# A change to a kernel

A Trainium2 kernel in raw Bass. Each change is traced through the code before it is run; then its result is given, and at the end why.

## The inputs

From the reference program:

~~~python
kernel_name = 'mk_gps_d1_gnn_r8_932bf4'
~~~

The reference program's inputs, by name, type and shape:

~~~text
x: float32 [6250, 256]
src: int32 [106250]
dst: int32 [106250]
edge_weight: float32 [106250]
L0_gnn_W1: float32 [256, 256]
L0_gnn_b1: float32 [256]
L0_gnn_W2: float32 [256, 256]
L0_gnn_b2: float32 [256]
L0_mix_Wqkv: float32 [256, 768]
L0_mix_Wout: float32 [256, 256]
L0_mix_gamma: float32 [256]
L0_ffn_Wr: float32 [256, 8]
L0_ffn_br: float32 [8]
L0_ffn_ln_g: float32 [8, 256]
L0_ffn_ln_b: float32 [8, 256]
L0_ffn_W1: float32 [8, 256, 1024]
L0_ffn_b1: float32 [8, 1024]
L0_ffn_W2: float32 [8, 1024, 256]
L0_ffn_b2: float32 [8, 256]
~~~

## The kernel

This version passes the check below. Parts that the changes do not touch are left out, as marked.

~~~python
import concourse.bass as bass
from concourse import mybir
from contextlib import ExitStack
F32 = mybir.dt.float32
F16 = mybir.dt.float16
I32 = mybir.dt.int32
U32 = mybir.dt.uint32
ALU = mybir.AluOpType
ACT = mybir.ActivationFunctionType
X = mybir.AxisListType.X
P = 128
N = 6250
D = 256
# ... lines 14 to 20 stand in the diff
PER_IT = 2 * HALF
EIT = -(-E // (P * PER_IT))
ET = EIT * PER_IT
EB = -(-ET // P)
GROUP = 4
W = 64
# ... lines 27 to 50 stand in the diff
                            gnn_W1, gnn_b1, gnn_W2, gnn_b2, Wqkv, Wout, gamma, Wr, br, out)
        with ExitStack() as part:
            experts(nc, part, banks, base, pid, ident, padrow, slots, ln_g, ln_b, ffn_W1, ffn_b1, ffn_W2, ffn_b2, out)
class Chain:
    def __init__(self, eng, sem, start=0):
        self.eng, self.sem, self.start, self.n = eng, sem, start, 0
    def did(self, ins):
        ins.then_inc(self.sem, 1)
        self.n += 1
    def settle(self):
        self.eng.wait_ge(self.sem, self.start + self.n)
# ... lines 62 to 64 left out
def nodes_and_edges(nc, part, banks, base, pid, ident, padrow, xn_table, slots, x, src, dst, edge_weight,
                    gnn_W1, gnn_b1, gnn_W2, gnn_b2, Wqkv, Wout, gamma, Wr, br, out):
    def sb(name, shape, dt=F32):
        return part.enter_context(nc.sbuf_tensor(name, shape, dt))
    def sem(name):
        return part.enter_context(nc.semaphore(name))
# ... lines 71 to 90 left out
    ends = sb("edge_ends", [P, 3, EB])
# ... lines 92 to 108 left out
    iota = sb("iota", [P, P])
# ... lines 110 to 113 left out
    zeros = sb("zeros", [P, D + KC])
# ... lines 115 to 123 left out
    brow = sb("brow", [1, 2, D])
# ... lines 125 to 131 stand in the diff
    xn_in = sb("xn_in", [P, D])
# ... lines 133 to 144 left out
    mv = sb("mv", [P, 3, 2])
# ... lines 146 to 148 left out
    rs = sb("rs", [P, 4])
# ... lines 150 to 152 left out
    x2n = sb("x2n", [P, D])
    x2T = sb("x2T", [P, KC, P])
    row = sb("row", [P, ROW])
    lg = sb("lg", [P, NEXP])
    top = sb("top", [P, NEXP])
    topi = sb("topi", [P, NEXP], U32)
    topf = sb("topf", [P, 2])
# ... lines 160 to 167 left out
    psT = banks[2]
# ... lines 169 to 175 left out
    s_const = sem("s_const")
# ... lines 177 to 203 left out
    s_got = [[sem(f"s_got{h}_{k}") for k in range(HALF)] for h in range(2)]
    s_mult = sem("s_mult")
    s_acc = sem("s_acc")
# ... lines 207 to 213 stand in the diff
    s_ckd = sem("s_ckd")
# ... lines 215 to 224 left out
    s_g = sem("s_g")
# ... lines 226 to 236 left out
    s_out = sem("s_out")
# ... lines 238 to 246 left out
    s_sc = [sem(f"s_sc{k}") for k in range(2)]
# ... lines 248 to 256 left out
    def _(sp):
# ... lines 258 to 264 left out
        sp.wait_ge(s_const, 3)
        sp.dma_start(xall[0:LAST, FULL, :], x[FULL * P:N, :]).then_inc(s_x[6], 16)
        with sp.Fori(0, 6) as g:
            for h in range(2):
                sp.wait_ge(s_xs, 2 * g + h + 1)
                sp.dma_start(xn_table[bass.ds((2 * g + h) * 4 * P, 4 * P), :].rearrange("(t p) d -> p t d", p=P),
                             xs[:, h, :, :]).then_inc(s_tab[h], 16)
                sp.wait_ge(s_tab[h], 16 * g + 16)
                sp.sem_inc(s_stored, 1)
# ... lines 274 to 280 stand in the diff
            sp.wait_ge(s_cT, t + 1)
            sp.dma_start(xin[0:rows, b, :], xn_table[bass.ds(t * P, rows), :]).then_inc(s_cl[b], 16)
        def xn_load(t):
            rows = rows_of(t)
            sp.wait_ge(s_nT, t + 1)
            sp.dma_start(xn_in[0:rows, :], xn_table[bass.ds(t * P, rows), :]).then_inc(s_nl, 16)
        def x_load(t):
            rows = rows_of(t)
            sp.wait_ge(s_x2free, t + 1)
            sp.dma_start(x_in[0:rows, :], x[bass.ds(t * P, rows), :]).then_inc(s_nlx, 16)
        def node_store(t):
            rows = rows_of(t)
# ... lines 293 to 300 stand in the diff
        with sp.Fori(0, FULL - 1) as t:
# ... lines 302 to 308 left out
        sp.wait_ge(s_out, 16 * NT + 16)
    @block.gpsimd
    def _(pool):
        def diagonal(buf, op, fill, pattern, mult, base_=0):
            return pool.affine_select(out=buf, in_=buf, compare_op=op, fill=fill, base=base_, pattern=pattern,
                                      channel_multiplier=mult)
        pool.memset(ident[:, :], 0.0).then_inc(s_gp, 1)
# ... lines 316 to 320 left out
        pool.iota(iota8[:, :], pattern=[[1, NEXP]], base=0, channel_multiplier=0,
                  allow_small_or_imprecise_dtypes=True).then_inc(s_gp, 1)
        pool.iota(base[:, :], pattern=[[CAP, NEXP]], base=0, channel_multiplier=0,
# ... lines 324 to 330 stand in the diff
                  allow_small_or_imprecise_dtypes=True).then_inc(s_gp, 1)
        pool.wait_ge(s_gp, 10)
        diagonal(ident[:, :], ALU.not_equal, 1.0, [[-1, P]], 1).then_inc(s_gp, 1)
        diagonal(tri[:, :], ALU.is_gt, 0.0, [[1, P]], -1).then_inc(s_gp, 1)
        view = first4[:, :].rearrange("p (g r) -> p g r", r=GROUP)
# ... lines 336 to 343 stand in the diff
        with pool.If(bad):
            with pool.Fori(0, ET) as t:
                pool.wait_ge(s_gi, t + 1)
                pool.sem_inc(s_hold, 1)
                pool.indirect_dma_start(out=got[0][:, 0, :], out_offset=None, in_=xn_table[:, :],
                                        in_offset=bass.IndirectOffsetOnAxis(ap=gidx[:, 0:1], axis=0)).then_inc(s_gg, 16)
        def gathers(i, h):
            pool.wait_ge(s_idx, 2 * i + h + 1)
            pool.sem_inc(s_hold, 1)
            for k in range(HALF):
                pool.indirect_dma_start(out=got[h][:, k, :], out_offset=None, in_=xn_table[:, :],
                                        in_offset=bass.IndirectOffsetOnAxis(ap=idx[h][:, k:k + 1], axis=0)
                                        ).then_inc(s_got[h][k], 16)
        def scatters(t):
            rows = rows_of(t)
            pool.wait_ge(s_slot, t + 2)
            pool.sem_inc(s_hold, 1)
            for k in range(2):
                pool.indirect_dma_start(out=slots[:, :], out_offset=bass.IndirectOffsetOnAxis(ap=slot[0:rows, k:k + 1], axis=0),
                                        in_=row[0:rows, :], in_offset=None).then_inc(s_sc[k], 16)
# ... lines 364 to 376 left out
    def _(act):
# ... lines 378 to 409 left out
        for c in range(KC):
            last = act.activation(xsT[:, 0, c, 0:P], banks[c][:, 0:P], ACT.Copy)
        last.then_inc(s_xsT, 1)
        for m, wt in enumerate((w1T, w2T)):
            act.wait_ge(s_wt, m + 1)
# ... lines 415 to 421 stand in the diff
        def context_exp(t, h):
# ... lines 423 to 436 left out
        def node(n, m):
# ... lines 438 to 455 left out
            for k in range(3):
                act.wait_ge(s_v, 3 * n + k + 1)
                act.activation(sd[r, k + 1:k + 2], mv[r, k, 1:2], ACT.Sqrt, bias=eps[r, 0:1]).then_inc(s_sd, 1)
                if k == 1:
                    act.wait_ge(s_x2T, n + 1)
                    act.activation(x2T[:, :, 0:rows], banks[7][:, 0:256].rearrange("p (c n) -> p c n", c=KC)[:, :, 0:rows],
                                   ACT.Copy).then_inc(s_x2Tc, 1)
# ... lines 463 to 472 left out
    def _(dve):
# ... lines 474 to 476 left out
        dve.memset(xall[:, FULL, :], 0.0).then_inc(s_const, 1)
# ... lines 478 to 485 stand in the diff
        LB = ET - (EB - 1) * P
# ... lines 487 to 501 left out
        dve.reduce_max(badc[:, :], ends[:, :, :].rearrange("p k b -> p (k b)"), axis=X).then_inc(s_bad, 1)
# ... lines 503 to 589 left out
        GPH = HALF // GROUP
# ... lines 591 to 595 left out
        def hots(i, h, ks=range(HALF)):
# ... lines 597 to 603 left out
        def adds(i, h):
            dve.wait_ge(s_mult, 2 * i + h + 1)
            stage(i + 1, h)
            if h == 0:
                dve.load(d0, dst0[0:1, bass.ds(i * 2 * GPH, 2 * GPH)])
            for g in range(GPH):
                dve.wait_ge(s_acc, 2 * GPH + (2 * i + h) * GPH + g)
                first = dve.snap(d0[h * GPH + g], min_val=0, max_val=N - 1)
                view = acc[:, :, bass.ds(first, W)]
                dve.tensor_tensor(view, view, psE[h][:, g * KC * W:(g + 1) * KC * W].rearrange("p (c w) -> p c w", c=KC),
                                  ALU.add).then_inc(s_acc, 1)
# ... lines 615 to 617 left out
        def keys_values(t, h):
# ... lines 619 to 621 left out
            dve.tensor_tensor(ek[r, h, :], psKV[h][r, 0:D], kmaxb[r, :], ALU.subtract)
            dve.tensor_scalar(v[r, h, :], psKV[h][r, D:2 * D], 0.0, None, op0=ALU.add).then_inc(s_ckd, 1)
# ... lines 624 to 632 stand in the diff
        with dve.Fori(0, CTX_IT - 1) as i:
# ... lines 634 to 639 left out
        def node_front(n, i):
# ... lines 641 to 644 left out
            dve.wait_ge(s_acc, 2 * GPH + 2 * GPH * (EIT if i is None else i))
            dve.scalar_tensor_tensor(out=sT[:, :, 0:rows], in0=nT[:, :, 0:rows], scalar=1.0,
                                     in1=acc[:, :, bass.ds(n * P, rows)], op0=ALU.add, op1=ALU.mult).then_inc(s_sT, 1)
# ... lines 648 to 650 left out
            ch.did(dve.reduce_max(hd[r, 0, :], q8, axis=X))
            fill(i, 1, (4,))
# ... lines 653 to 658 stand in the diff
            dve.tensor_tensor(qn8, eq8, hd[r, 2, :].unsqueeze(2).to_broadcast([rows, HEADS, DH]), ALU.mult).then_inc(s_qn, 1)
            dve.wait_ge(s_gr, n + 2)
            dve.scalar_tensor_tensor(out=gl[r, :], in0=gr[r, :], scalar=0.2, in1=gr[r, :], op0=ALU.mult, op1=ALU.max).then_inc(s_lk, 1)
            assert ch.n == FRONT, ch.n
        def node_back(n, i):
# ... lines 664 to 668 left out
            dve.bn_aggr(mv[r, 0, :], bn[r, 0, :]).then_inc(s_v, 1)
# ... lines 670 to 706 left out
            dve.bn_aggr(mv[r, 2, :], bn[r, 2, :]).then_inc(s_v, 1)
            assert ch.n == BACK, ch.n
        def router_top(m, i):
# ... lines 710 to 719 left out
            ch.settle()
            dve.tensor_tensor(gt[r, 0:1], top[r, 1:2], top[r, 0:1], ALU.subtract).then_inc(s_d, 1)
# ... lines 722 to 732 stand in the diff
            ch.settle()
            dve.tensor_tensor(oh[r, 2, :], oh[r, 0, :], oh[r, 1, :], ALU.add).then_inc(s_both, 1)
            fill(i, 1, (3,))
            return ch
# ... lines 737 to 742 stand in the diff
            ch.did(dve.tensor_tensor(rk[r, :], banks[7][r, 264:264 + NEXP], base[r, :], ALU.add))
            ch.settle()
            ch.did(dve.reciprocal(gt[r, 3:4], gt[r, 2:3]))
# ... lines 746 to 759 left out
        def node(i, n, m):
# ... lines 761 to 764 left out
            node_front(n, i)
# ... lines 766 to 775 stand in the diff
        dve.wait_ge(s_cc, NT + 2)
        one(dve.reciprocal(ksum[:, :], psC[:, D:D + KC]))
        one(dve.tensor_scalar(ksum[:, :], ksum[:, :], float(DH) ** -0.5, None, op0=ALU.mult))
# ... lines 779 to 796 left out
    def _(pe):
# ... lines 798 to 804 stand in the diff
        pe.sem_inc(s_stored, 2)
# ... lines 806 to 810 left out
        pe.wait_ge(s_const, 10)
# ... lines 812 to 823 left out
        mm(banks[6][:, 0:P], badc[:, 0:1].to_broadcast([P, P]), ident[:, :], True, True).then_inc(s_badb, 1)
# ... lines 825 to 868 left out
        def edges(i, q):
            h, g = divmod(q, HALF // GROUP)
            if g == 0:
                pe.wait_ge(s_acc, (2 * i + h + 1) * (HALF // GROUP))
                pe.wait_ge(s_hot, 2 * i + h + 1)
            for k in range(g * GROUP, (g + 1) * GROUP):
                pe.wait_ge(s_got[h][k], 16 * i + 16)
                for c in range(KC):
                    last = mm(psE[h][:, (g * KC + c) * W:(g * KC + c + 1) * W], got[h][:, k, c * P:(c + 1) * P],
                              hot[h][:, k, :], g == 0 and k == 0 and c == 0, k == HALF - 1 and c == KC - 1,
                              skip_group_check=True)
            if k == HALF - 1:
                last.then_inc(s_mult, 1)
        def ctx_T(t, b, loads):
            h, rows = b % 2, rows_of(t)
            pe.wait_ge(s_cl[b], 16 * loads)
            pe.wait_ge(s_cx, t + 1)
            for k in range(KC):
                last = pe.transpose(psTc[h][:, k * P:k * P + rows], xin[0:rows, b, k * P:(k + 1) * P], ident[0:rows, 0:rows])
            last.then_inc(s_cT, 1)
# ... lines 889 to 902 left out
            last.then_inc(s_cc, 1)
# ... lines 904 to 912 stand in the diff
        mm(psC[:, 0:D + KC], zeros[:, 0:P], zeros[:, 0:D + KC], True, False, skip_group_check=True)
        ctx_T(0, 0, 1)
        ctx_T(1, 1, 1)
# ... lines 916 to 952 left out
        def node_mix(n):
            rows = rows_of(n)
            pe.wait_ge(s_qTc, n + 1)
            for c in range(KC):
                last = mm(banks[6][0:rows, 0:D], qT[:, c, 0:rows], M[:, c, :], c == 0, c == KC - 1)
            last.then_inc(s_mix, 1)
# ... lines 959 to 970 left out
        def ranks(m):
            rows = rows_of(m)
            pe.wait_ge(s_both, m + 1)
            mm(banks[7][0:rows, 264:264 + NEXP], tri[0:rows, 0:rows], oh[0:rows, 2, :], True, True)
# ... lines 975 to 991 stand in the diff
            node(i, i - (CTX_IT + 1), i - (CTX_IT + 2))
# ... lines 993 to 996 left out
def experts(nc, part, banks, base, pid, ident, padrow, slots, ln_g, ln_b, ffn_W1, ffn_b1, ffn_W2, ffn_b2, out):
    def sb(name, shape, dt=F32):
        return part.enter_context(nc.sbuf_tensor(name, shape, dt))
# ... lines 1000 to 1044 stand in the diff
    s_w1s = sem("f_w1s")
    s_hi = sem("f_hi")
    s_hi2 = sem("f_hi2")
    s_lo = sem("f_lo")
    s_pb = sem("f_pb")
    s_pi = sem("f_pi")
    s_pad = sem("f_pad")
    s_tab = sem("f_tab")
    s_padded = sem("f_padded")
    s_xe = [sem(f"f_xe{h}") for h in range(2)]
    s_hold = sem("f_hold")
    s_T = sem("f_T")
    s_xh = sem("f_xh")
    s_xl = sem("f_xl")
    s_H = sem("f_H")
    s_gelu = sem("f_gelu")
    s_hh = sem("f_hh")
    s_hl = sem("f_hl")
    s_Y = sem("f_Y")
    s_y1 = sem("f_y1")
    s_gt = sem("f_gt")
# ... lines 1066 to 1072 stand in the diff
        sp.dma_start(grow[:, 0, :], ln_g).then_inc(s_b, 16)
        sp.dma_start(grow[:, 1, :], ln_b).then_inc(s_b, 16)
        sp.dma_start(b1raw[:, :], ffn_b1).then_inc(s_b, 16)
        sp.dma_start(b2[:, :], ffn_b2.rearrange("e d -> (e d)").partition_broadcast(P)).then_inc(s_b, 16)
# ... lines 1077 to 1140 stand in the diff
            tile(2 * i + 1, 1)
    @block.vector
    def _(dve):
# ... lines 1144 to 1169 stand in the diff
        ch(dve.tensor_copy(b1[:, :].rearrange("p (e c) -> p e c", c=HC),
                           banks[0][:, 32:96].rearrange("p (c e) -> p e c", c=HC)))
        dve.sem_inc(s_bTc, 1)
# ... lines 1173 to 1246 stand in the diff
                pe.transpose(banks[0][:, (2 * k + c) * NEXP:(2 * k + c + 1) * NEXP], grow[:, k, c * P:(c + 1) * P], ident[0:NEXP, 0:NEXP])
        for c in range(HC):
            last = pe.transpose(banks[0][:, 32 + c * NEXP:32 + (c + 1) * NEXP], b1raw[:, c * P:(c + 1) * P], ident[0:NEXP, 0:NEXP])
# ... lines 1250 to 1259 stand in the diff
        def transposes(j, h, i):
# ... lines 1261 to 1306 stand in the diff
_PAD = {'src': 0, 'dst': N - 1, 'edge_weight': 0}
def kernel(**inputs):
# ... lines 1309 to 1313 left out
    arrays, args = {}, []
    for name in _INS:
        a = _np.ascontiguousarray(inputs[name])
        if name in _PAD:
# ... lines 1318 to 1324 stand in the diff
~~~

## The check

Each version is built for the chip and then run in the instruction-level simulator with its race detector on. The run must end, and the outputs must be finite and agree with the reference within bounds. A version can fail by a data race, a semaphore race, a deadlock, NaN or inf, wrong values, a read of memory that it has not written, or a refusal by the build. The simulator fills memory that was never written with NaN and refuses most reads of bytes that still belong to an earlier tile.

## Change 1, to the kernel above

~~~diff
--- before.py
+++ after.py
@@ -14,7 +14,7 @@
 KC = D // P
 NT = -(-N // P)
 FULL = N // P
-LAG = 8
+LAG = 6
 LAST = N - FULL * P
 E = 106250
 HALF = 8
@@ -27,24 +27,25 @@
 ACCN = NT * P + W
 HEADS = 8
 DH = D // HEADS
-CTX = 4
+CTX = 8
 CTX_IT = FULL // CTX
+XB = 4
 NEXP = 8
 H = 1024
 HC = H // P
-CAP = NT * P + P
+CAP = NT * P + 2 * P
 ROW = D + 4
-SLOT_TILES = 2 * (-(-(2 * N // P + NEXP) // 2))
+PAIRS = 2 * (-(-(2 * N // (2 * P) + NEXP) // 2))
 WSCALE = 64.0
 def program(nc, x, src, dst, edge_weight, gnn_W1, gnn_b1, gnn_W2, gnn_b2, Wqkv, Wout, gamma,
             Wr, br, ln_g, ln_b, ffn_W1, ffn_b1, ffn_W2, ffn_b2, out):
     xn_table = nc.dram_tensor("xn_table", (N, D), F32, kind="Internal").ap()
-    slots = nc.dram_tensor("slots", (NEXP * CAP + P, ROW), F32, kind="Internal").ap()
+    slots = nc.dram_tensor("slots", (NEXP * CAP + 2 * P, ROW), F32, kind="Internal").ap()
     with ExitStack() as ctx:
         base = ctx.enter_context(nc.sbuf_tensor("base", [P, NEXP], F32))
         pid = ctx.enter_context(nc.sbuf_tensor("pid", [P, 1], F32))
         ident = ctx.enter_context(nc.sbuf_tensor("ident", [P, P], F32))
-        padrow = ctx.enter_context(nc.sbuf_tensor("padrow", [P, ROW], F32))
+        padrow = ctx.enter_context(nc.sbuf_tensor("padrow", [P, 2, ROW], F32))
         banks = [ctx.enter_context(nc.psum_tensor(f"bank{i}", [P, 512], F32)) for i in range(8)]
         with ExitStack() as part:
             nodes_and_edges(nc, part, banks, base, pid, ident, padrow, xn_table, slots, x, src, dst, edge_weight,
@@ -125,7 +126,7 @@
     bsum = sb("bsum", [1, D])
     br_row = sb("br_row", [1, NEXP])
     gam = sb("gam", [P, D])
-    xin = sb("xin", [P, CTX, D])
+    xin = sb("xin", [P, XB, D])
     xT = sb("xT", [P, 2, KC, P])
     ek = sb("ek", [P, 2, D])
     v = sb("v", [P, 2, D])
@@ -207,7 +208,7 @@
     s_hold = sem("s_hold")
     s_holdv, s_holdp = sem("s_holdv"), sem("s_holdp")
     s_gi, s_gg, s_gm, s_gd, s_gc = (sem(f"s_general{i}") for i in range(5))
-    s_cl = [sem(f"s_cl{b}") for b in range(CTX)]
+    s_cl = [sem(f"s_cl{b}") for b in range(XB)]
     s_cT = sem("s_cT")
     s_cx = sem("s_cx")
     s_ckv = sem("s_ckv")
@@ -274,7 +275,7 @@
         sp.wait_ge(s_xs, 13)
         sp.dma_start(xn_table[FULL * P:N, :], xs[0:LAST, 0, 0, :]).then_inc(s_tab[0], 16)
         sp.wait_ge(s_tab[0], 16 * 7)
-        sp.dma_start(out[N:N + P, :], zeros[:, 0:D]).then_inc(s_out, 16)
+        sp.dma_start(out[N:N + 2 * P, :].rearrange("(a p) d -> p a d", p=P), zeros[:, 0:D].unsqueeze(1).to_broadcast([P, 2, D])).then_inc(s_out, 16)
         sp.sem_inc(s_table, 1)
         def context_load(t, b):
             rows = rows_of(t)
@@ -293,8 +294,8 @@
             sp.wait_ge(s_x2, t + 1)
             sp.dma_start(out[bass.ds(t * P, rows), :], x2[0:rows, :]).then_inc(s_out, 16)
         with sp.Fori(0, CTX_IT) as i:
-            for b in range(CTX):
-                context_load(i * CTX + b, b)
+            for c in range(CTX):
+                context_load(i * CTX + c, c % XB)
         context_load(FULL, 0)
         xn_load(0)
         x_load(0)
@@ -324,7 +325,7 @@
                   allow_small_or_imprecise_dtypes=True).then_inc(s_gp, 1)
         pool.iota(floor_[:, :], pattern=[[P, EB]], base=0, channel_multiplier=1,
                   allow_small_or_imprecise_dtypes=True).then_inc(s_gp, 1)
-        pool.iota(padrow[:, D:D + 1], pattern=[[0, 1]], base=N, channel_multiplier=1,
+        pool.iota(padrow[:, :, D], pattern=[[P, 2]], base=N, channel_multiplier=1,
                   allow_small_or_imprecise_dtypes=True).then_inc(s_gp, 1)
         pool.memset(first4[:, :], 1.0).then_inc(s_gp, 1)
         pool.iota(tokens[:, :], pattern=[[P, NT]], base=0, channel_multiplier=1,
@@ -336,8 +337,7 @@
         diagonal(view, ALU.is_equal, 0.0, [[-GROUP, P // GROUP], [0, GROUP]], 1).then_inc(s_gp, 1)
         pool.wait_ge(s_const, 10)
         for k in range(2):
-            r = slice(k * P // 2, (k + 1) * P // 2)
-            pool.dma_start(slots[NEXP * CAP + k * P // 2:NEXP * CAP + (k + 1) * P // 2, :], padrow[r, :]).then_inc(s_sc[k], 16)
+            pool.dma_start(slots[NEXP * CAP + k * P:NEXP * CAP + (k + 1) * P, :], padrow[:, k, :]).then_inc(s_sc[k], 16)
         pool.wait_ge(s_flag, 1)
         pool.wait_ge(s_table, 1)
         bad = pool.value_load(flag[0:1, 0:1], min_val=0, max_val=1)
@@ -415,7 +415,7 @@
             act.activation(wt[:, :, :].rearrange("p c n -> p (c n)"), banks[4 + m][:, :], ACT.Copy).then_inc(s_wtc, 1)
         def context_copy(t, h):
             rows = rows_of(t)
-            act.wait_ge(s_cT, t + CTX + 1)
+            act.wait_ge(s_cT, t + XB + 1)
             act.wait_ge(s_ckv, t + 1)
             act.activation(xT[:, h, :, 0:rows], psTc[h][:, 0:256].rearrange("p (c n) -> p c n", c=KC)[:, :, 0:rows],
                            ACT.Copy).then_inc(s_cx, 1)
@@ -478,8 +478,8 @@
         dve.memset(ones[:, :], 1.0).then_inc(s_const, 1)
         dve.memset(zeros[:, :], 0.0).then_inc(s_const, 1)
         dve.memset(eps[:, :], 1e-5).then_inc(s_const, 1)
-        dve.memset(padrow[:, 0:D], 0.0).then_inc(s_const, 1)
-        dve.memset(padrow[:, D + 1:ROW], 0.0).then_inc(s_const, 1)
+        dve.memset(padrow[:, :, 0:D], 0.0).then_inc(s_const, 1)
+        dve.memset(padrow[:, :, D + 1:ROW], 0.0).then_inc(s_const, 1)
         dve.memset(bd[:, :, :], 0.0).then_inc(s_const, 1)
         for buf in (srcT, dstT, wT):
             dve.memset(buf[:, ET:ET + PER_IT], 0.0).then_inc(s_const, 1)
@@ -624,9 +624,9 @@
         def context_iteration(i):
             hots(i, 1)
             for c in range(CTX):
-                if c % 2:
-                    adds(i, c // 2)
-                if c == 1:
+                if c % 4 == 3:
+                    adds(i, c // 4)
+                if c == 3:
                     hots(i + 1, 0)
                 keys_values(i * CTX + c + 1, (c + 1) % 2)
         keys_values(0, 0)
@@ -653,6 +653,8 @@
             ch.settle()
             dve.tensor_tensor(qs8, q8, hd[r, 0, :].unsqueeze(2).to_broadcast([rows, HEADS, DH]), ALU.subtract).then_inc(s_qs, 1)
             fill(i, 1, (5, 6, 7))
+            if i is not None:
+                adds(i, 0)
             dve.wait_ge(s_eq, n + 1)
             ch(dve.reduce_sum(hd[r, 1, :], eq8, axis=X))
             ch(dve.reciprocal(hd[r, 2, :], hd[r, 1, :]))
@@ -722,11 +724,7 @@
             ch.did(dve.max_index(topi[r, :], top[r, :], lg[r, :]))
             fill(i, 1, (1,))
             ch.settle()
-            ch.did(dve.tensor_copy(topf[r, :], topi[r, 0:2]))
-            for k in range(2):
-                dve.wait_ge(s_sc[k], 16 * m + 16)
-            ch.did(dve.tensor_scalar(row[r, 0:D], x2n[r, :], mv[r, 2, 0:1], rs[r, 3:4], op0=ALU.subtract, op1=ALU.mult))
-            ch.settle()
+            ch(dve.tensor_copy(topf[r, :], topi[r, 0:2]))
             ch.did(dve.tensor_scalar(oh[r, 0, :], iota8[r, :], topf[r, 0:1], None, op0=ALU.is_equal))
             ch.did(dve.tensor_scalar(oh[r, 1, :], iota8[r, :], topf[r, 1:2], None, op0=ALU.is_equal))
             fill(i, 1, (2,))
@@ -737,6 +735,9 @@
         def router_slots(m, ch):
             rows = rows_of(m)
             r = slice(0, rows)
+            for k in range(2):
+                dve.wait_ge(s_sc[k], 16 * m + 16)
+            ch.did(dve.tensor_scalar(row[r, 0:D], x2n[r, :], mv[r, 2, 0:1], rs[r, 3:4], op0=ALU.subtract, op1=ALU.mult))
             dve.wait_ge(s_ed, m + 1)
             ch.did(dve.tensor_scalar(gt[r, 2:3], gt[r, 1:2], 1.0, None, op0=ALU.add))
             dve.wait_ge(s_rank, m + 1)
@@ -766,10 +767,8 @@
             if m is not None:
                 router_slots(m, ch)
             if i is not None:
-                adds(i, 0)
+                adds(i, 1)
             node_back(n, None if i is None else i + 1)
-            if i is not None:
-                adds(i, 1)
         hots(CTX_IT, 1)
         adds(CTX_IT, 0)
         hots(CTX_IT + 1, 0)
@@ -798,7 +797,7 @@
         def mm(o, lhsT, rhs, start, stop, **kw):
             return pe.matmul(o, lhsT, rhs, start=start, stop=stop, **kw)
         pe.sem_inc(s_kT, 2)
-        pe.sem_inc(s_cT, CTX)
+        pe.sem_inc(s_cT, XB)
         pe.sem_inc(s_ckv, 2)
         pe.sem_inc(s_cc, 2)
         pe.sem_inc(s_nT, 1)
@@ -904,9 +903,10 @@
         def context_iteration(i):
             for c in range(CTX):
                 t = i * CTX + c
-                edges(i, c)
+                if c % 2 == 0:
+                    edges(i, c // 2)
                 if not (isinstance(t, int) and t + 2 > FULL):
-                    ctx_T(t + 2, (c + 2) % CTX, i + 1 + (c + 2) // CTX)
+                    ctx_T(t + 2, (c + 2) % XB, i * (CTX // XB) + (c + 2) // XB + 1)
                 ctx_sum(t, c % 2)
                 ctx_kv(t + 1, (c + 1) % 2)
         pe.wait_ge(s_wtc, 3)
@@ -975,17 +975,16 @@
             mm(banks[7][:, 272:272 + NEXP], ones[0:rows, :], oh[0:rows, 2, :], True, True).then_inc(s_rank, 1)
         def node(i, n, m):
             node_in(n)
+            if i is not None:
+                edges(i, 0)
+                edges(i, 1)
             if m is not None:
                 ranks(m)
-            if i is not None:
-                edges(i, 0)
             node_mid(n)
-            if i is not None:
-                edges(i, 1)
-            node_mix(n)
             if i is not None:
                 edges(i, 2)
                 edges(i, 3)
+            node_mix(n)
             node_logits(n)
         node(CTX_IT + 1, 0, None)
         with pe.Fori(CTX_IT + 2, EIT) as i:
@@ -1000,45 +999,49 @@
     def sem(name):
         return part.enter_context(nc.semaphore(name))
     W1N, W2N = KC * H, HC * D
+    NP = -(-N // (2 * P))
     w1h, w1l = (sb(n, [P, NEXP * W1N], F16) for n in ("w1h", "w1l"))
     w2h, w2l = (sb(n, [P, NEXP * W2N], F16) for n in ("w2h", "w2l"))
-    w1s = sb("w1s", [P, W1N])
-    w2s = sb("w2s", [P, W2N])
+    stage0 = sb("stage0", [P, W1N + W2N])
+    h32 = sb("h32", [P, 2, HC, 2 * P])
+    stages = [stage0[:, :], h32[:, :, :, :].rearrange("p h c n -> p (h c n)")]
+    w1s = [st[:, 0:W1N] for st in stages]
+    w2s = [st[:, W1N:W1N + W2N] for st in stages]
     gT = sb("gT", [P, KC, NEXP])
     bT = sb("bT", [P, KC, NEXP])
-    grow = sb("grow", [NEXP, 2, D])
-    b1raw = sb("b1raw", [NEXP, H])
     b1 = sb("b1", [P, NEXP * HC])
     b2 = sb("b2", [P, NEXP * D])
     cnt = sb("cnt", [P, NEXP])
     tiles = sb("tiles", [P, NEXP])
     ends = sb("ends", [P, NEXP])
-    ks = sb("ks", [P, NT])
-    big = sb("big", [P, NEXP, SLOT_TILES])
-    js = sb("js", [P, SLOT_TILES])
-    ej = sb("ej", [P, SLOT_TILES])
-    sj = sb("sj", [P, SLOT_TILES])
-    ro = sb("ro", [P, SLOT_TILES])
-    roff = sb("roff", [P, SLOT_TILES], I32)
-    eidx = sb("eidx", [P, SLOT_TILES], I32)
+    ks = sb("ks", [P, NP])
+    big = sb("big", [P, NEXP, PAIRS])
+    js = sb("js", [P, PAIRS])
+    ej = sb("ej", [P, PAIRS])
+    sj = sb("sj", [P, PAIRS])
+    ro = sb("ro", [P, PAIRS])
+    roff = sb("roff", [P, PAIRS], I32)
+    eidx = sb("eidx", [P, PAIRS], I32)
+    woff = sb("woff", [P, PAIRS], I32)
     reg0 = sb("reg0", [P, NEXP])
-    padf = sb("padf", [P, NEXP])
-    padi = sb("padi", [P, NEXP], I32)
-    xe = sb("xe", [P, 2, ROW])
-    xh, xl = (sb(n, [P, 2, KC, P], F16) for n in ("xh", "xl"))
-    h32 = sb("h32", [P, 2, HC, P])
-    hh, hl = (sb(n, [P, 2, HC, P], F16) for n in ("hh", "hl"))
+    padf = sb("padf", [P, 2, NEXP])
+    padi = sb("padi", [P, 2, NEXP], I32)
+    xe = sb("xe", [P, 2, 2, ROW])
+    xh, xl = (sb(n, [P, 2, KC, 2 * P], F16) for n in ("xh", "xl"))
+    hh, hl = (sb(n, [P, 2, HC, 2 * P], F16) for n in ("hh", "hl"))
     y = sb("y", [P, 2, D])
-    yg = sb("yg", [P, 2, D])
-    gates = sb("gates", [P, SLOT_TILES])
-    tokf = sb("tokf", [P, SLOT_TILES])
-    toki = [sb(f"toki{h}", [P, 1], I32) for h in range(2)]
+    yg = sb("yg", [P, 2, 2, D])
+    grow = y[0:NEXP, :, :]
+    b1raw = yg[0:NEXP, :, :, :].rearrange("e a b d -> e (a b d)")
+    gates = sb("gates", [P, PAIRS, 2])
+    tokf = sb("tokf", [P, PAIRS, 2])
+    toki = [sb(f"toki{h}", [P, 2], I32) for h in range(2)]
     psT = [banks[0], banks[7]]
-    psH = [[banks[1], banks[2]], [banks[3], banks[4]]]
+    psH = banks[1:5]
     psY = [banks[5], banks[6]]
     s_c = sem("f_c")
     s_ch = sem("f_ch")
-    s_l = [sem(f"f_l{i}") for i in range(2)]
+    s_l = [[sem(f"f_l{i}_{b}") for b in range(2)] for i in range(2)]
     s_b = sem("f_b")
     s_bT = sem("f_bT")
     s_bTc = sem("f_bTc")
@@ -1066,7 +1069,7 @@
     s_y = sem("f_y")
     s_add = sem("f_add")
     s_g = sem("f_g")
-    JT = SLOT_TILES // 2
+    JT = PAIRS // 2
     block = part.enter_context(nc.Block())
     @block.sync
     def _(sp):
@@ -1077,64 +1080,61 @@
         w1v = ffn_W1.rearrange("e (c p) h -> e p c h", p=P)
         w2v = ffn_W2.rearrange("e (c p) d -> e p c d", p=P)
         for e in range(NEXP):
-            if e:
-                sp.wait_ge(s_lo, e)
-            sp.dma_start(w1s[:, :].rearrange("p (c h) -> p c h", c=KC), w1v[e]).then_inc(s_l[0], 16)
-            sp.dma_start(w2s[:, :].rearrange("p (c d) -> p c d", c=HC), w2v[e]).then_inc(s_l[1], 16)
+            b = e % 2
+            if e >= 2:
+                sp.wait_ge(s_lo, e - 1)
+            sp.dma_start(w1s[b].rearrange("p (c h) -> p c h", c=KC), w1v[e]).then_inc(s_l[0][b], 16)
+            sp.dma_start(w2s[b].rearrange("p (c d) -> p c d", c=HC), w2v[e]).then_inc(s_l[1][b], 16)
         sp.wait_ge(s_tab, 1)
-        sp.wait_ge(s_padded, 16 * NEXP)
+        sp.wait_ge(s_padded, 32 * NEXP)
         with sp.Fori(0, JT) as i:
             for h in range(2):
                 j = 2 * i + h
                 r = sp.value_load(roff[0:1, bass.ds(j, 1)], min_val=0, max_val=NEXP * CAP)
                 sp.wait_ge(s_xl, j + 1)
-                sp.dma_start(xe[:, h, :], slots[bass.ds(r, P), :]).then_inc(s_xe[h], 16)
+                sp.dma_start(xe[:, h, :, :], slots[bass.ds(r, 2 * P), :].rearrange("(a p) d -> p a d", p=P)).then_inc(s_xe[h], 16)
     @block.gpsimd
     def _(pool):
-        pool.iota(ks[:, :], pattern=[[P, NT]], base=0, channel_multiplier=0,
+        pool.iota(ks[:, :], pattern=[[2 * P, NP]], base=0, channel_multiplier=0,
                   allow_small_or_imprecise_dtypes=True).then_inc(s_c, 1)
-        pool.iota(js[:, :], pattern=[[1, SLOT_TILES]], base=0, channel_multiplier=0,
+        pool.iota(js[:, :], pattern=[[1, PAIRS]], base=0, channel_multiplier=0,
                   allow_small_or_imprecise_dtypes=True).then_inc(s_c, 1)
         pool.iota(reg0[:, :], pattern=[[CAP, NEXP]], base=0, channel_multiplier=0,
                   allow_small_or_imprecise_dtypes=True).then_inc(s_c, 1)
         pool.wait_ge(s_pad, 1)
         for e in range(NEXP):
-            pool.indirect_dma_start(out=slots[:, :], out_offset=bass.IndirectOffsetOnAxis(ap=padi[:, e:e + 1], axis=0),
-                                    in_=padrow[:, :], in_offset=None).then_inc(s_padded, 16)
+            for a in range(2):
+                pool.indirect_dma_start(out=slots[:, :], out_offset=bass.IndirectOffsetOnAxis(ap=padi[:, a, e:e + 1], axis=0),
+                                        in_=padrow[:, a, :], in_offset=None).then_inc(s_padded, 16)
         with pool.Fori(0, JT) as i:
             for h in range(2):
                 j = 2 * i + h
                 pool.wait_ge(s_y, j + 3)
-                if h:
-                    pool.wait_ge(s_add, 32 * i + 16)
-                    pool.sem_inc(s_hold, 1)
-                else:
-                    pool.wait_ge(s_g, i + 1)
-                    pool.sem_inc(s_hold, 1)
-                pool.indirect_dma_start(out=out[:, :], out_offset=bass.IndirectOffsetOnAxis(ap=toki[h][:, 0:1], axis=0),
-                                        in_=yg[:, h, :], in_offset=None, compute_op=ALU.add).then_inc(s_add, 16)
-            pool.wait_ge(s_add, 32 * i + 32)
-            pool.sem_inc(s_g, 1)
+                pool.sem_inc(s_hold, 1)
+                for a in range(2):
+                    pool.indirect_dma_start(out=out[:, :], out_offset=bass.IndirectOffsetOnAxis(ap=toki[h][:, a:a + 1], axis=0),
+                                            in_=yg[:, h, a, :], in_offset=None, compute_op=ALU.add).then_inc(s_add, 16)
+                pool.wait_ge(s_add, 32 * j + 32)
+                pool.sem_inc(s_g, 1)
     @block.scalar
     def _(act):
         for e in range(NEXP):
+            b = e % 2
+            act.wait_ge(s_l[1][b], 16 * (e // 2) + 16)
+            act.activation(w2h[:, e * W2N:(e + 1) * W2N], w2s[b], ACT.Copy, scale=WSCALE).then_inc(s_hi2, 1)
             act.wait_ge(s_w1s, e + 1)
-            act.activation(w1h[:, e * W1N:(e + 1) * W1N], w1s[:, :], ACT.Copy).then_inc(s_hi, 1)
-            act.wait_ge(s_l[1], 16 * e + 16)
-            act.activation(w2h[:, e * W2N:(e + 1) * W2N], w2s[:, :], ACT.Copy, scale=WSCALE).then_inc(s_hi2, 1)
-        def gelu(j, h, m, e8):
-            act.wait_ge(s_H, 2 * j + 5 + m)
-            act.sem_inc(s_hold, 1)
-            for c in range(4):
-                last = act.activation(h32[:, h, 4 * m + c, :], psH[h][m][:, c * P:(c + 1) * P], ACT.Gelu,
-                                      bias=b1[:, bass.ds(e8 + (4 * m + c), 1)], scale=1.0 / WSCALE)
-            last.then_inc(s_gelu, 1)
+            act.activation(w1h[:, e * W1N:(e + 1) * W1N], w1s[b], ACT.Copy).then_inc(s_hi, 1)
         def tile(j, h):
             act.wait_ge(s_hl, j + 1)
             act.sem_inc(s_hold, 1)
             e8 = act.value_load(eidx[0:1, bass.ds(j, 1)], min_val=0, max_val=NEXP - 1) * HC
-            gelu(j, h, 0, e8)
-            gelu(j, h, 1, e8)
+            for q in range(4):
+                act.wait_ge(s_H, 4 * j + 5 + q)
+                act.sem_inc(s_hold, 1)
+                for c in range(2):
+                    last = act.activation(h32[:, h, 2 * q + c, :], psH[q][:, c * 2 * P:(c + 1) * 2 * P], ACT.Gelu,
+                                          bias=b1[:, bass.ds(e8 + (2 * q + c), 1)], scale=1.0 / WSCALE)
+                last.then_inc(s_gelu, 1)
         act.wait_ge(s_tab, 1)
         with act.Fori(0, JT) as i:
             tile(2 * i, 0)
@@ -1144,26 +1144,29 @@
         ch = Chain(dve, s_ch)
         dve.wait_ge(s_c, 3)
         ch(dve.tensor_tensor(cnt[:, :], base[:, :], reg0[:, :], ALU.subtract))
-        ch(dve.tensor_scalar(padf[:, :], base[:, :], pid[:, 0:1], None, op0=ALU.add))
-        dve.tensor_copy(padi[:, :], padf[:, :]).then_inc(s_pad, 1)
-        ch(dve.tensor_tensor(big[:, :, 0:NT], cnt[:, :].unsqueeze(2).to_broadcast([P, NEXP, NT]),
-                             ks[:, :].unsqueeze(1).to_broadcast([P, NEXP, NT]), ALU.is_gt))
-        ch(dve.reduce_sum(tiles[:, :], big[:, :, 0:NT], axis=X))
+        ch(dve.tensor_scalar(padf[:, 0, :], base[:, :], pid[:, 0:1], None, op0=ALU.add))
+        ch(dve.tensor_scalar(padf[:, 1, :], padf[:, 0, :], float(P), None, op0=ALU.add))
+        dve.tensor_copy(padi[:, :, :], padf[:, :, :]).then_inc(s_pad, 1)
+        ch(dve.tensor_tensor(big[:, :, 0:NP], cnt[:, :].unsqueeze(2).to_broadcast([P, NEXP, NP]),
+                             ks[:, :].unsqueeze(1).to_broadcast([P, NEXP, NP]), ALU.is_gt))
+        ch(dve.reduce_sum(tiles[:, :], big[:, :, 0:NP], axis=X))
         ch(dve.tensor_copy(ends[:, 0:1], tiles[:, 0:1]))
         for e in range(1, NEXP):
             ch(dve.tensor_tensor(ends[:, e:e + 1], ends[:, e - 1:e], tiles[:, e:e + 1], ALU.add))
-        ch(dve.tensor_tensor(big[:, :, :], js[:, :].unsqueeze(1).to_broadcast([P, NEXP, SLOT_TILES]),
-                             ends[:, :].unsqueeze(2).to_broadcast([P, NEXP, SLOT_TILES]), ALU.is_ge))
+        ch(dve.tensor_tensor(big[:, :, :], js[:, :].unsqueeze(1).to_broadcast([P, NEXP, PAIRS]),
+                             ends[:, :].unsqueeze(2).to_broadcast([P, NEXP, PAIRS]), ALU.is_ge))
         ch(dve.reduce_sum(ej[:, :], big[:, :, :].rearrange("p e j -> p j e"), axis=X))
-        ch(dve.tensor_tensor(big[:, :, :], big[:, :, :], tiles[:, :].unsqueeze(2).to_broadcast([P, NEXP, SLOT_TILES]), ALU.mult))
+        ch(dve.tensor_tensor(big[:, :, :], big[:, :, :], tiles[:, :].unsqueeze(2).to_broadcast([P, NEXP, PAIRS]), ALU.mult))
         ch(dve.reduce_sum(sj[:, :], big[:, :, :].rearrange("p e j -> p j e"), axis=X))
         ch(dve.tensor_tensor(sj[:, :], js[:, :], sj[:, :], ALU.subtract))
-        ch(dve.tensor_scalar(sj[:, :], sj[:, :], float(P), None, op0=ALU.mult))
+        ch(dve.tensor_scalar(sj[:, :], sj[:, :], float(2 * P), None, op0=ALU.mult))
         ch(dve.scalar_tensor_tensor(out=ro[:, :], in0=ej[:, :], scalar=float(CAP), in1=sj[:, :], op0=ALU.mult, op1=ALU.add))
         ch(dve.tensor_scalar(ro[:, :], ro[:, :], float(NEXP * CAP), None, op0=ALU.min))
         ch(dve.tensor_copy(roff[:, :], ro[:, :]))
         ch(dve.tensor_scalar(sj[:, :], ej[:, :], float(NEXP - 1), None, op0=ALU.min))
         ch(dve.tensor_copy(eidx[:, :], sj[:, :]))
+        ch(dve.tensor_scalar(sj[:, :], sj[:, :], float(W1N), None, op0=ALU.mult))
+        ch(dve.tensor_copy(woff[:, :], sj[:, :]))
         dve.wait_ge(s_bT, 1)
         ch(dve.tensor_copy(gT[:, :, :].rearrange("p c e -> p (c e)"), banks[0][:, 0:16]))
         ch(dve.tensor_copy(bT[:, :, :].rearrange("p c e -> p (c e)"), banks[0][:, 16:32]))
@@ -1173,74 +1176,75 @@
         for e in range(NEXP):
             dve.wait_ge(s_pb, e + 1)
             ch(dve.tensor_tensor(b1[:, e * HC:(e + 1) * HC], b1[:, e * HC:(e + 1) * HC], banks[1][:, (e % 2) * HC:(e % 2) * HC + HC], ALU.add))
+            b = e % 2
             for c in range(KC):
-                last = dve.tensor_scalar(w1s[:, c * H:(c + 1) * H], w1s[:, c * H:(c + 1) * H], gT[:, c, e:e + 1], WSCALE,
+                last = dve.tensor_scalar(w1s[b][:, c * H:(c + 1) * H], w1s[b][:, c * H:(c + 1) * H], gT[:, c, e:e + 1], WSCALE,
                                          op0=ALU.mult, op1=ALU.mult)
             last.then_inc(s_w1s, 1)
+            dve.wait_ge(s_hi2, e + 1)
+            dve.scalar_tensor_tensor(out=w2l[:, e * W2N:(e + 1) * W2N], in0=w2s[b], scalar=WSCALE,
+                                     in1=w2h[:, e * W2N:(e + 1) * W2N], op0=ALU.mult, op1=ALU.subtract)
             dve.wait_ge(s_hi, e + 1)
-            dve.tensor_tensor(w1l[:, e * W1N:(e + 1) * W1N], w1s[:, :], w1h[:, e * W1N:(e + 1) * W1N], ALU.subtract)
-            dve.wait_ge(s_hi2, e + 1)
-            dve.scalar_tensor_tensor(out=w2l[:, e * W2N:(e + 1) * W2N], in0=w2s[:, :], scalar=WSCALE,
-                                     in1=w2h[:, e * W2N:(e + 1) * W2N], op0=ALU.mult, op1=ALU.subtract).then_inc(s_lo, 1)
+            dve.tensor_tensor(w1l[:, e * W1N:(e + 1) * W1N], w1s[b], w1h[:, e * W1N:(e + 1) * W1N], ALU.subtract).then_inc(s_lo, 1)
         dve.wait_ge(s_lo, NEXP)
         dve.sem_inc(s_tab, 1)
         dve.sem_inc(s_hl, 2)
         dve.sem_inc(s_y, 2)
         dve.sem_inc(s_H, 4)
-        dve.sem_inc(s_hh, 2)
-        def split_x(j, h):
-            dve.wait_ge(s_xe[h], 16 * (j // 2 if isinstance(j, int) else pair(j, h)) + 16)
-            dve.tensor_scalar(gates[:, bass.ds(j, 1)], xe[:, h, D + 1:D + 2], ej[:, bass.ds(j, 1)], None, op0=ALU.is_equal).then_inc(s_gt, 1)
-            dve.tensor_scalar(tokf[:, bass.ds(j, 1)], xe[:, h, D:D + 1], 0.0, None, op0=ALU.add)
-            dve.wait_ge(s_gt, j + 1)
-            dve.scalar_tensor_tensor(out=gates[:, bass.ds(j, 1)], in0=gates[:, bass.ds(j, 1)], scalar=xe[:, h, D + 3:D + 4],
-                                     in1=xe[:, h, D + 2:D + 3], op0=ALU.mult, op1=ALU.add)
+        def split_x(j, h, i):
+            dve.wait_ge(s_xe[h], 16 * i + 16)
+            g = gates[:, bass.ds(j, 1), :].rearrange("p a b -> p (a b)")
+            dve.tensor_scalar(g, xe[:, h, :, D + 1], ej[:, bass.ds(j, 1)], None, op0=ALU.is_equal).then_inc(s_gt, 1)
+            dve.tensor_scalar(tokf[:, bass.ds(j, 1), :].rearrange("p a b -> p (a b)"), xe[:, h, :, D], 0.0, None, op0=ALU.add)
+            dve.wait_ge(s_gt, 2 * j + 1)
+            dve.tensor_tensor(g, g, xe[:, h, :, D + 3], ALU.mult).then_inc(s_gt, 1)
             dve.wait_ge(s_T, j + 3)
-            dve.wait_ge(s_H, 2 * j + 2)
-            dve.tensor_copy(xh[:, h, :, :].rearrange("p c n -> p (c n)"), psT[h][:, 0:256]).then_inc(s_xh, 1)
+            dve.wait_ge(s_H, 4 * j + 1)
+            dve.tensor_copy(xh[:, h, :, :].rearrange("p c n -> p (c n)"), psT[h][:, :]).then_inc(s_xh, 1)
+            dve.wait_ge(s_gt, 2 * j + 2)
+            dve.tensor_tensor(g, g, xe[:, h, :, D + 2], ALU.add)
             dve.wait_ge(s_xh, j + 1)
-            dve.tensor_tensor(xl[:, h, :, :].rearrange("p c n -> p (c n)"), psT[h][:, 0:256],
+            dve.tensor_tensor(xl[:, h, :, :].rearrange("p c n -> p (c n)"), psT[h][:, :],
                               xh[:, h, :, :].rearrange("p c n -> p (c n)"), ALU.subtract).then_inc(s_xl, 1)
-        at = [None, None]
-        def pair(j, h):
-            return at[h]
         def split_h(j, h):
             dve.wait_ge(s_Y, j + 1)
-            for m in range(2):
-                dve.wait_ge(s_gelu, 2 * j + m + 5)
-                dve.tensor_copy(hh[:, h, 4 * m:4 * m + 4, :], h32[:, h, 4 * m:4 * m + 4, :]).then_inc(s_hh, 1)
-                dve.wait_ge(s_hh, 2 * j + m + 3)
-                last = dve.tensor_tensor(hl[:, h, 4 * m:4 * m + 4, :], h32[:, h, 4 * m:4 * m + 4, :], hh[:, h, 4 * m:4 * m + 4, :], ALU.subtract)
+            for q in range(4):
+                two_ = slice(2 * q, 2 * q + 2)
+                dve.wait_ge(s_gelu, 4 * j + q + 5)
+                dve.tensor_copy(hh[:, h, two_, :], h32[:, h, two_, :]).then_inc(s_hh, 1)
+                dve.wait_ge(s_hh, 4 * j + q + 1)
+                last = dve.tensor_tensor(hl[:, h, two_, :], h32[:, h, two_, :], hh[:, h, two_, :], ALU.subtract)
             last.then_inc(s_hl, 1)
-        def gated(j, h, i):
+        def gated(j, h):
             e = dve.value_load(eidx[0:1, bass.ds(j, 1)], min_val=0, max_val=NEXP - 1)
             dve.wait_ge(s_Y, j + 3)
-            dve.scalar_tensor_tensor(out=y[:, h, :], in0=psY[h][:, 0:D], scalar=1.0 / WSCALE,
-                                     in1=b2[:, bass.ds(e * D, D)], op0=ALU.mult, op1=ALU.add).then_inc(s_y1, 1)
+            dve.scalar_tensor_tensor(out=y[:, :, :], in0=psY[h][:, :].rearrange("p (a d) -> p a d", a=2), scalar=1.0 / WSCALE,
+                                     in1=b2[:, bass.ds(e * D, D)].unsqueeze(1).to_broadcast([P, 2, D]),
+                                     op0=ALU.mult, op1=ALU.add).then_inc(s_y1, 1)
             dve.wait_ge(s_y1, j + 1)
-            dve.wait_ge(s_g, i + 1)
-            dve.tensor_scalar(toki[h][:, :], tokf[:, bass.ds(j, 1)], 0.0, None, op0=ALU.add)
-            dve.tensor_scalar(yg[:, h, :], y[:, h, :], gates[:, bass.ds(j, 1)], None, op0=ALU.mult).then_inc(s_y, 1)
-        split_x(0, 0)
-        split_x(1, 1)
+            dve.wait_ge(s_g, j + 1)
+            dve.tensor_scalar(toki[h][:, :], tokf[:, bass.ds(j, 1), :].rearrange("p a b -> p (a b)"), 0.0, None, op0=ALU.add)
+            for a in range(2):
+                last = dve.tensor_scalar(yg[:, h, a, :], y[:, a, :], gates[:, bass.ds(j, 1), a], None, op0=ALU.mult)
+            last.then_inc(s_y, 1)
+        split_x(0, 0, 0)
+        split_x(1, 1, 0)
         split_h(0, 0)
         with dve.Fori(0, JT - 1) as i:
-            at[0] = i + 1
-            split_x(2 * i + 2, 0)
+            split_x(2 * i + 2, 0, i + 1)
             split_h(2 * i + 1, 1)
-            gated(2 * i, 0, i)
-            at[1] = i + 1
-            split_x(2 * i + 3, 1)
+            gated(2 * i, 0)
+            split_x(2 * i + 3, 1, i + 1)
             split_h(2 * i + 2, 0)
-            gated(2 * i + 1, 1, i)
-        split_h(SLOT_TILES - 1, 1)
-        gated(SLOT_TILES - 2, 0, JT - 1)
-        gated(SLOT_TILES - 1, 1, JT - 1)
+            gated(2 * i + 1, 1)
+        split_h(PAIRS - 1, 1)
+        gated(PAIRS - 2, 0)
+        gated(PAIRS - 1, 1)
     @block.tensor
     def _(pe):
         pe.sem_inc(s_T, 2)
         pe.sem_inc(s_Y, 2)
-        pe.sem_inc(s_g, 1)
+        pe.sem_inc(s_g, 2)
         pe.wait_ge(s_b, 64)
         for c in range(KC):
             for k in range(2):
@@ -1250,10 +1254,10 @@
         last.then_inc(s_bT, 1)
         pe.wait_ge(s_bTc, 1)
         for e in range(NEXP):
-            pe.wait_ge(s_l[0], 16 * e + 16)
+            pe.wait_ge(s_l[0][e % 2], 16 * (e // 2) + 16)
             for c in range(HC):
                 for k in range(KC):
-                    last = pe.matmul(banks[1][:, (e % 2) * HC + c:(e % 2) * HC + c + 1], w1s[:, k * H + c * P:k * H + (c + 1) * P],
+                    last = pe.matmul(banks[1][:, (e % 2) * HC + c:(e % 2) * HC + c + 1], w1s[e % 2][:, k * H + c * P:k * H + (c + 1) * P],
                                      bT[:, k, e:e + 1], start=k == 0, stop=k == KC - 1)
             last.then_inc(s_pb, 1)
         pe.wait_ge(s_tab, 1)
@@ -1261,46 +1265,53 @@
             pe.wait_ge(s_xe[h], 16 * i + 16)
             pe.wait_ge(s_xl, j + 1)
             for c in range(KC):
-                last = pe.transpose(psT[h][:, c * P:(c + 1) * P], xe[:, h, c * P:(c + 1) * P], ident[:, :])
+                for a in range(2):
+                    last = pe.transpose(psT[h][:, (2 * c + a) * P:(2 * c + a + 1) * P], xe[:, h, a, c * P:(c + 1) * P], ident[:, :])
             last.then_inc(s_T, 1)
-        def up(j, h, between=None):
-            e = pe.value_load(eidx[0:1, bass.ds(j, 1)], min_val=0, max_val=NEXP - 1) * W1N
-            pe.wait_ge(s_gelu, 2 * j + 2)
+        def up(j, h, e, between=None):
             pe.wait_ge(s_xl, j + 3)
-            for m in range(2):
-                for c in range(4):
+            for q in range(4):
+                pe.wait_ge(s_gelu, 4 * j + q + 1)
+                for c in range(2):
                     first = True
                     for k in range(KC):
-                        at = bass.ds(e + (k * H + (4 * m + c) * P), P)
+                        at = bass.ds(e + (k * H + (2 * q + c) * P), P)
                         for w, xp in ((w1h, xh), (w1h, xl), (w1l, xh)):
-                            last = pe.matmul(psH[h][m][:, c * P:(c + 1) * P], w[:, at], xp[:, h, k, :], start=first,
+                            last = pe.matmul(psH[q][:, c * 2 * P:(c + 1) * 2 * P], w[:, at], xp[:, h, k, :], start=first,
                                              stop=k == KC - 1 and w is w1l)
                             first = False
                 last.then_inc(s_H, 1)
-                if between and m == 0:
+                if between and q == 2:
                     between()
-        def down(j, h):
-            e = pe.value_load(eidx[0:1, bass.ds(j, 1)], min_val=0, max_val=NEXP - 1) * W2N
+        def down(j, h, e):
             pe.wait_ge(s_hl, j + 3)
             pe.wait_ge(s_y, j + 1)
-            for c in range(HC):
-                at = bass.ds(e + c * D, D)
-                for hp, w in ((hh, w2h), (hh, w2l), (hl, w2h)):
-                    last = pe.matmul(psY[h][:, 0:D], hp[:, h, c, :], w[:, at], start=c == 0 and hp is hh and w is w2h,
-                                     stop=c == HC - 1 and hp is hl)
+            for a in range(2):
+                for c in range(HC):
+                    at = bass.ds(e + c * D, D)
+                    for hp, w in ((hh, w2h), (hh, w2l), (hl, w2h)):
+                        last = pe.matmul(psY[h][:, a * D:(a + 1) * D], hp[:, h, c, a * P:(a + 1) * P], w[:, at],
+                                         start=c == 0 and hp is hh and w is w2h, stop=c == HC - 1 and hp is hl)
             last.then_inc(s_Y, 1)
         pe.sem_inc(s_xl, 2)
         pe.sem_inc(s_gelu, 4)
+        starts = [pe.alloc_register(f"weights{k}") for k in range(3)]
+        def weights_of(j, count):
+            pe.load(starts[0:count], woff[0:1, bass.ds(j, count)])
+            return [pe.snap(s, min_val=0, max_val=(NEXP - 1) * W1N) for s in starts[0:count]]
         transposes(0, 0, 0)
-        up(0, 0, lambda: transposes(1, 1, 0))
+        e = weights_of(0, 1)
+        up(0, 0, e[0], lambda: transposes(1, 1, 0))
         with pe.Fori(0, JT - 1) as i:
-            up(2 * i + 1, 1, lambda: transposes(2 * i + 2, 0, i + 1))
-            down(2 * i, 0)
-            up(2 * i + 2, 0, lambda: transposes(2 * i + 3, 1, i + 1))
-            down(2 * i + 1, 1)
-        up(SLOT_TILES - 1, 1)
-        down(SLOT_TILES - 2, 0)
-        down(SLOT_TILES - 1, 1)
+            e = weights_of(2 * i, 3)
+            up(2 * i + 1, 1, e[1], lambda: transposes(2 * i + 2, 0, i + 1))
+            down(2 * i, 0, e[0])
+            up(2 * i + 2, 0, e[2], lambda: transposes(2 * i + 3, 1, i + 1))
+            down(2 * i + 1, 1, e[1])
+        e = weights_of(PAIRS - 2, 2)
+        up(PAIRS - 1, 1, e[1])
+        down(PAIRS - 2, 0, e[0])
+        down(PAIRS - 1, 1, e[1])
 _INS = ['x', 'src', 'dst', 'edge_weight', 'L0_gnn_W1', 'L0_gnn_b1', 'L0_gnn_W2', 'L0_gnn_b2', 'L0_mix_Wqkv',
         'L0_mix_Wout', 'L0_mix_gamma', 'L0_ffn_Wr', 'L0_ffn_br', 'L0_ffn_ln_g', 'L0_ffn_ln_b', 'L0_ffn_W1',
         'L0_ffn_b1', 'L0_ffn_W2', 'L0_ffn_b2']
@@ -1318,7 +1329,7 @@
             a = _np.pad(a, (0, ET * P - E), constant_values=_PAD[name])
         arrays[f"in_{name}_dram"] = a
         args.append(nc.dram_tensor(f"in_{name}_dram", a.shape, _mybir.dt.from_np(a.dtype), kind="ExternalInput").ap())
-    args.append(nc.dram_tensor("out_0_dram", (N + P, D), _mybir.dt.float32, kind="ExternalOutput").ap())
+    args.append(nc.dram_tensor("out_0_dram", (N + 2 * P, D), _mybir.dt.float32, kind="ExternalOutput").ap())
     program(nc, *args)
     r = _run(nc, [arrays], core_ids=[0])
     return r.results[0]["out_0_dram"][:N]
~~~

### Trace

1. Hunks in order.
- Constants: LAG 6, CTX 8, XB 4, CAP 6528, PAIRS = 2·⌈(48+8)/2⌉ = 56; `slots`, `padrow`, `out` get two pad tiles.
- `xin`, `s_cl`, the `s_cT` preset and `context_copy` follow XB.
- SP zeroes `out[N:N+2P]`; pad iota, memsets and DMAs cover `padrow[:, k, :]`.
- `context_iteration` (DVE, PE): one edge iteration per 8 tiles.
- `adds(i,0)` moves into `node_front`, `adds(i,1)` before `node_back`; the `row` write moves to `router_slots`; PE `node` is reordered.
- `experts`: pairs of tiles, two weight stages (the second is `h32`), `grow` and `b1raw` alias `y` and `yg`, `psH = banks[1:5]`, `woff`, new counts on `s_l`, `s_H`, `s_gelu`, `s_hh`, `s_gt`, `s_g`, `s_add`.

2. Iteration count. EIT = ⌈106250/2048⌉ = 52, FULL 48, NT 49. Before: CTX_IT 12, node loop i = 14..51, n = i−13 = 1..38. After: CTX_IT 6, i = 8..51, n = i−7 = 1..44. The nodes left after the loop, and the use of LAG, are in omitted lines. With n = i−7, node n needs edges up to about (n+1)·2176, while i·2048 are added: n = 44 needs 97920, 51·2048 = 104448 are done, which suffices for sorted edges.

3. Context ring. `context_load(t)` waits `s_cT >= t+1` with preset 4, so slot t%4 is free after transposes of t−4. PE waits for load number 2i + (c+2)//4 + 1 for tile 8i+c+2: tile 2 gives 1, tile 4 gives 2, tile 9 (i=0, c=7) gives 3 = 9//4+1, tile 48 (i=5, c=6) gives 13 on slot 0, matching `context_load(FULL, 0)`. Counts agree.

4. Context order. PE issues edge groups 0,1 at c=0,2 (`s_mult` for h=0) and 2,3 at c=4,6. DVE `adds(i,0)` at c=3 follows `keys_values` up to tile 8i+3, which PE's `ctx_kv` supplies at c=2; `adds(i,1)` at c=7 needs c=6, and PE at c=6 needs `ctx_sum(8i+6)`, whose keys DVE makes at c=5. `hots(i,1)` comes first in the iteration. No cycle.

5. Node order. PE: `node_in`, edges 0,1, `ranks`, `node_mid`, edges 2,3, `node_mix`. `edges(i,0)` needs `hots(i,0)` and `adds(i−1,0)`, both from the previous node (`node_back(n, i+1)` fills). `adds(i,0)` sits after `fill(i,1,(5,6,7))` and needs only edges 0,1. `edges(i,2)` needs all `hots(i,1)` fills, issued in `router_top` and the front, before `adds(i,1)`. The `sT` read of `acc` comes before `adds(i,0)` overwrites a window: between them `s_sT` flows onward, and `ch.settle()` waits a later DVE instruction on the in-order queue. The moved `row` write keeps its `s_sc` waits and still precedes `node_back`, which rewrites `x2n`, `mv[2]`; `row` is published through the chain's settles before `s_slot` (omitted).

6. SBUF of `experts`, bytes per partition: weights 4·32768 = 131072; stage0 16384; h32 16384; gT, bT 128; b1 256; b2 8192; cnt, tiles, ends, reg0 128; ks 100; big 1792; seven PAIRS vectors 1568; padf, padi 128; xe 4160; xh, xl 4096; hh, hl 16384; y 2048; yg 4096; gates, tokf 896; toki 16; base, pid, ident, padrow 2628. Sum 210456. The Trainium skill, "SBUF — State Buffer", gives about 208 KiB usable, so about 2,400 bytes remain; 32-byte alignment over some 40 tensors costs under 1.3 KiB. It fits.

7. Aliases. `grow` in `y`, `b1raw` in `yg` (1024 elements = H): PE reads them before `s_bT`; DVE waits `s_bT` long before `gated`. Stage 1 = `h32` (4096 floats = W1N+W2N): last readers are PE (`s_pb`), ACT (`s_hi`, `s_hi2`), DVE (`s_lo`); DVE waits all, then `s_tab`, which ACT waits before gelu. Reload of stage b for e waits `s_lo >= e−1`, expert e−2 complete; `s_lo` sits on the last DVE reader, after `s_hi`, `s_hi2`. `s_l[i][b]` counts 16·(e//2)+16: e=7 gives 64, four loads on b=1.

8. Bias matmuls in bank 1. Before, load e waited `s_lo >= e`, so PE's write for expert e followed DVE's read for e−1. Now load e waits only `s_lo >= e−1`, and PE waits only `s_l[0][e%2]`. For e=0,1 SP waits nothing: both loads issue at once. PE does `wait_ge(s_bTc,1)`, long after the loads, runs 16 matmuls for e=0 into columns 0..7, increments `s_pb`, then at once writes columns 8..15 of `banks[1]` for e=1. DVE, released by `s_pb >= 1`, reads `banks[1][:, 0:8]`. Nothing orders that read against PE's e=1 writes: same bank, all quadrants, disjoint columns. The Trainium skill, "PSUM — Partial Sum Buffer", states that a different address in the same bank × quadrant still collides. Same columns are safe: PE e+2 needs load e+2, after `s_lo >= e+1`, after DVE's read of e. The unordered pair repeats for every e → e+1. This is a bank conflict.

9. Expert loop. Presets: `s_H` 4, `s_gelu` 4, `s_hl`, `s_y`, `s_xl`, `s_T`, `s_Y`, `s_g` 2. `up(j)` q waits `s_gelu >= 4j+q+1`: gelu(j−1,q) makes 4+4(j−1)+q+1, so bank `psH[q]` is free. ACT waits 4j+5+q, the count after up(j,q). `split_x(j)` waits `s_H >= 4j+1`, while up(j−2) ends at 4j: it needs up(j−1,q=0), which needs `s_xl` of j−1; no cycle (j=0 passes on the preset; j=1 needs 5). `s_hh` counts 4j+q+1 with no preset. `s_gt` two per j. `gated(j)` waits `s_g >= j+1`: scatter j−2 done, freeing `yg[h]`, `toki[h]`. Shared `y`: `gated(j+1)` writes after `split_x`/`split_h` self-waits on later DVE instructions; in the tail, `gated(55)` follows `gated(54)` with only `s_Y` between, a same-engine overwrite in queue order.

10. Scatter-adds. The two per j target distinct tokens of one expert; pads a=0 use N..N+127, a=1 N+128.., so a partial pair: rows past cnt are pad indices 0..255 in order, all distinct. Both complete before `s_g`. Empty pairs read the global pad rows, written on `s_sc`. Pad rows base..base+255 fit in CAP. Pairs needed ≤ 48+8 = 56.

11. `down`: the a=1 group's `start` clears bits after the a=0 group has finished; data stays. W1N = W2N = 2048, so `woff` serves both; N=256 outputs fit a bank. `xe` reload waits `s_xl >= j+1`, after DVE's reads of j−2.

12. Weighing. Counts, space and aliases close. The one open fault is step 8: the double-staged loads remove the ordering between PE's write of bank 1 for expert e+1 and DVE's read of bank 1 for expert e. It is unordered on every schedule, from e=0. The forecast is a PSUM bank conflict reported as a data race.

Verdict before the run: it fails with a data race (chance of passing: 42 in 100).

### Result

The version failed with a data race.

~~~text
PsumBankConflict: PSUM bank conflict (core 0): DVE READ(bank1) and the earlier PE WRITE(bank1) both use PSUM bank 1, partitions 0-31, and nothing orders them: the earlier instruction is PE instruction #3266 and engine DVE is only synchronized with PE instructions through #3257.
Prior Instruction I-4048 :  PE Matmult out=[dt.float32@bank1_set+12:[[512, 128], [1, 1]]] in=[dt.float32@bT_set+1:[[16, 128], [1, 1]], dt.float32@h32_set+512:[[4096, 128], [1, 128]]] start_tensor_calc=True stop_tensor_calc=False tile_size=(128, 128) tile_position=(0, 0) 
Current Instruction I-3594 : DVE TensorTensor wait:S[f_pb]>=1 out=[dt.float32@b1_set:[[64, 128], [1, 8]]] in=[dt.float32@b1_set:[[64, 128], [1, 8]], dt.float32@bank1_set:[[512, 128], [1, 8]]] op=AluOpType.add  update:S[f_ch]++1
Prior Instruction Traceback:
  File
~~~

## Why change 1 failed

Another version passed the same check. Against the failing version:

~~~diff
--- before.py
+++ after.py
@@ -1175,7 +1175,7 @@
         dve.sem_inc(s_bTc, 1)
         for e in range(NEXP):
             dve.wait_ge(s_pb, e + 1)
-            ch(dve.tensor_tensor(b1[:, e * HC:(e + 1) * HC], b1[:, e * HC:(e + 1) * HC], banks[1][:, (e % 2) * HC:(e % 2) * HC + HC], ALU.add))
+            ch(dve.tensor_tensor(b1[:, e * HC:(e + 1) * HC], b1[:, e * HC:(e + 1) * HC], banks[1 + e % 2][:, 0:HC], ALU.add))
             b = e % 2
             for c in range(KC):
                 last = dve.tensor_scalar(w1s[b][:, c * H:(c + 1) * H], w1s[b][:, c * H:(c + 1) * H], gT[:, c, e:e + 1], WSCALE,
@@ -1217,6 +1217,7 @@
             last.then_inc(s_hl, 1)
         def gated(j, h):
             e = dve.value_load(eidx[0:1, bass.ds(j, 1)], min_val=0, max_val=NEXP - 1)
+            dve.wait_ge(s_y, j + 2)
             dve.wait_ge(s_Y, j + 3)
             dve.scalar_tensor_tensor(out=y[:, :, :], in0=psY[h][:, :].rearrange("p (a d) -> p a d", a=2), scalar=1.0 / WSCALE,
                                      in1=b2[:, bass.ds(e * D, D)].unsqueeze(1).to_broadcast([P, 2, D]),
@@ -1257,7 +1258,7 @@
             pe.wait_ge(s_l[0][e % 2], 16 * (e // 2) + 16)
             for c in range(HC):
                 for k in range(KC):
-                    last = pe.matmul(banks[1][:, (e % 2) * HC + c:(e % 2) * HC + c + 1], w1s[e % 2][:, k * H + c * P:k * H + (c + 1) * P],
+                    last = pe.matmul(banks[1 + e % 2][:, c:c + 1], w1s[e % 2][:, k * H + c * P:k * H + (c + 1) * P],
                                      bT[:, k, e:e + 1], start=k == 0, stop=k == KC - 1)
             last.then_inc(s_pb, 1)
         pe.wait_ge(s_tab, 1)
~~~

The change left the bias products of both weight stages in one PSUM bank: PE writes `banks[1][:, (e % 2) * HC + c ...]` and DVE reads `banks[1][:, (e % 2) * HC:(e % 2) * HC + HC]`. In the passing kernel these same lines were protected by the single stage: `if e: sp.wait_ge(s_lo, e)` held load e, and so PE's matmuls for e, until DVE had finished expert e−1. With `if e >= 2: sp.wait_ge(s_lo, e - 1)`, expert 1 loads at once, and PE waits only on `s_l[0][1]`.

The message shows this pair. I-3594 reads columns 0..7 of bank 1 after `f_pb>=1`, which orders it behind PE #3257, the last matmul of e=0. I-4048 is #3266, nine later: e=1, c=4, k=0, writing column 8+4 = 12 from `h32_set+512` = 4·128. The columns are disjoint, but the Trainium skill, "PSUM — Partial Sum Buffer", states that two engines on one bank × quadrant collide whatever the address, with an error status and mostly wrong reads, so on the chip the kernel would be at fault wherever the two overlap in time.

The repair uses `banks[1 + e % 2]` in both places. It cures the fault: expert e+1 writes the other bank, and reuse by e+2 stays behind `s_lo >= e+1`. The passing version has one more difference, `dve.wait_ge(s_y, j + 2)` in `gated`: with the preset of 2 on `s_y` it holds the write of the shared `y` until the reads of `y` in `gated(j-1)` are done. It does not touch bank 1 and has no part in the reported fault.

The trace in hindsight. The forecast was right. Step 8 decided it, naming the removed `s_lo` ordering, the e=0 read and the e=1 write in bank 1; the message confirms that pair. Step 12's claim that step 8 is the one open fault is not settled, because of step 9. The SBUF sum of step 6 recounts to 210456, and the build accepted the kernel. Steps 2 and 5 rested on left-out lines (the trailing nodes, the use of LAG, the publication of `row` before `s_slot`); the near version's pass leaves no fault there in the simulator. Step 9 closed the tail overwrite of `y` on queue order alone, which no printed wait supports: `s_Y >= 58` orders `gated(55)` only behind `gated(53)`. The passing version adds `dve.wait_ge(s_y, j + 2)` at exactly that place; the failing run stopped before it, so neither run shows whether the overwrite without that wait passes.

To carry over. When a staging buffer is doubled and its reload wait is relaxed by one trip, list every PSUM bank that the old wait also guarded; a TensorE write and a VectorE read in different columns of one bank × quadrant still conflict unless a semaphore or a barrier orders them.
